# A change to a kernel

A Trainium2 kernel in raw Bass. Each change is traced through the code before it is run; then its result is given, and at the end why.

## The inputs

From the reference program:

~~~python
kernel_name = 'mk_xattn_ffn_d2_seqx_r8_f35d84'
~~~

The reference program's inputs, by name, type and shape:

~~~text
x: float32 [32, 128, 128]
ctx_1024: float32 [32, 77, 128]
L0_xattn_Wq: float32 [128, 128]
L0_xattn_bq: float32 [128]
L0_xattn_Wk: float32 [128, 128]
L0_xattn_bk: float32 [128]
L0_xattn_Wv: float32 [128, 128]
L0_xattn_bv: float32 [128]
L0_xattn_Wo: float32 [128, 128]
L0_xattn_bo: float32 [128]
L0_ffn_Wg: float32 [128, 16]
L0_ffn_w1: float32 [16, 128, 512]
L0_ffn_w2: float32 [16, 512, 128]
L1_ffn_W_up: float32 [512, 128]
L1_ffn_W_down: float32 [128, 512]
L1_ffn_W_q: float32 [512, 128]
L1_ffn_keys: float32 [4, 64, 2, 64]
L1_ffn_down_embed: float32 [512, 128]
L1_ffn_up_embed: float32 [512, 128]
~~~

## The kernel

This version passes the check below. Parts that the changes do not touch are left out, as marked.

~~~python
from contextlib import ExitStack
import numpy as np
import concourse.bass as bass
from concourse import mybir
F32 = mybir.dt.float32
BF16 = mybir.dt.bfloat16
U32 = mybir.dt.uint32
ALU = mybir.AluOpType
ACT = mybir.ActivationFunctionType
AXX = mybir.AxisListType.X
P = 128
D = 128
NT = 32
BT = 4
TT = 2 * BT
NB = NT // BT
NI = NB // 2
# ... lines 18 to 54 left out
def program(nc, a):
    with ExitStack() as ctx:
        def sb(name, shape, dt=F32):
            return ctx.enter_context(nc.sbuf_tensor(f"{name}_sb", shape, dt))
        def sem(name):
            return ctx.enter_context(nc.semaphore(name))
        bank = [ctx.enter_context(nc.psum_tensor(f"bank{n}", [P, 512], F32)) for n in range(8)]
        two = range(2)
        x_all = sb("x_all", [P, NT, D])
        ctx_nat = sb("ctx_nat", [TK, NT, D])
        ctx_t = sb("ctx_t", [P, NT, TK])
        ident = sb("ident", [P, P])
        head_mask = sb("head_mask", [P, KA])
        before = sb("before", [P, P], BF16)
        ones_bf = sb("ones_bf", [P, P], BF16)
        ones_row = sb("ones_row", [1, P])
# ... lines 71 to 77 stand in the diff
        zeros = arena[:, 2, 0:1024]
        he = [arena[:, 0, p * FC * CAP:(p + 1) * FC * CAP].rearrange("p (c s) -> p c s", c=FC) for p in two]
        xe = [arena[:, 1, b * CAP:(b + 1) * CAP].rearrange("p (s d) -> p s d", s=2) for b in range(NBUF)]
        xe_t = [arena[:, 1, (NBUF + p) * CAP:(NBUF + p + 1) * CAP] for p in two]
        ye = [arena[:, 1, (NBUF + 2 + p) * CAP:(NBUF + 3 + p) * CAP].rearrange("p (s d) -> p s d", s=2) for p in two]
        xh_t = [arena[:, 3, p * BT * P:(p + 1) * BT * P].rearrange("p (b t) -> p b t", b=BT) for p in two]
        wq = sb("wq", [P, D])
        wk_t = sb("wk_t", [P, D])
        wv_t = sb("wv_t", [P, D])
        wo_t = sb("wo_t", [P, D])
        bq = sb("bq", [P, 1])
        bk = sb("bk", [P, 1])
        bv = sb("bv", [P, 1])
        bo_rows = sb("bo_rows", [KA, D])
        wg = sb("wg", [P, NE])
        w_up_t = sb("w_up_t", [P, F])
        w_down_t = sb("w_down_t", [P, FC, D])
        down_t = sb("down_t", [P, PE_N])
        up_e = sb("up_e", [P, FC, D])
        wq1 = sb("wq1", [P, HP, D])
        keys1 = sb("keys1", [P, HP, NK])
# ... lines 99 to 112 stand in the diff
        vm = [sb(f"vm{p}", [P, BT, KA]) for p in two]
        gk = [sb(f"gk{p}", [P, BT, KA]) for p in two]
        ck = [sb(f"ck{p}", [1, BT, KA]) for p in two]
        uv = [sb(f"uv{p}", [KA, BT, D]) for p in two]
        smax = [sb(f"smax{p}", [P, BT * HEADS_A]) for p in two]
        ssum = [sb(f"ssum{p}", [P, BT * HEADS_A]) for p in two]
        attn = [sb(f"attn{p}", [P, BT, KA]) for p in two]
        attn_t = [sb(f"attn_t{p}", [KA, BT, P]) for p in two]
        xh = [sb(f"xh{p}", [P, BT, D]) for p in two]
        logit = sb("logit", [P, TT, NE])
        lmax = sb("lmax", [P, TT, 8])
        lidx = sb("lidx", [P, TT, 8], U32)
        lexp = sb("lexp", [P, TT, NE])
        lsum = sb("lsum", [P, TT])
        eidx = sb("eidx", [P, TT])
        onehot = sb("onehot", [P, TT, NE], BF16)
        ohsum = sb("ohsum", [P, NE])
        carry = sb("carry", [P, NE], BF16)
        place = sb("place", [P, TT, NE])
        loc = sb("loc", [P, TT])
        valid = sb("valid", [P, TT])
        slot = sb("slot", [P, TT])
        row_f = sb("row_f", [P, TT])
        scatter_row = sb("scatter_row", [P, TT], U32)
# ... lines 137 to 144 left out
        x3_t = sb("x3_t", [P, NT, P])
# ... lines 146 to 159 left out
        wts_kv, wts_a, wts_d, wts_z, ctx_in = map(sem, "wts_kv wts_a wts_d wts_z ctx_in".split())
# ... lines 161 to 165 left out
        (stat1_ready, rstd1_ready, stat2_ready, rstd2_ready, xn_ready, xnt_mm, xnt_ready, kv_mm, km_ready, vm_ready, g_mm, g_ready, u_mm, u_ready,
         sc_mm, shift_ready, exp_ready, attn_ready, at_mm, at_ready, o_mm, x1_ready, xh_ready, xht_mm, xht_ready,
         lg_mm, lshift_ready, lexp_ready, oh_ready, carry_ready, loc_mm, loc_read, rows_ready) = map(sem, (
            "stat1_ready rstd1_ready stat2_ready rstd2_ready xn_ready xnt_mm xnt_ready kv_mm km_ready vm_ready g_mm g_ready u_mm u_ready "
            "sc_mm shift_ready exp_ready attn_ready at_mm at_ready o_mm x1_ready xh_ready xht_mm xht_ready "
            "lg_mm lshift_ready lexp_ready oh_ready carry_ready loc_mm loc_read rows_ready").split())
# ... lines 172 to 175 left out
        xet_mm, xet_ready, h_mm, h_lo, h_hi, y_mm, y_ready = map(sem, "xet_mm xet_ready h_mm h_lo h_hi y_mm y_ready".split())
# ... lines 177 to 179 left out
        (x2_ready, cstat2_ready, crstd2_ready, cstat3_ready, crstd3_ready, cxn_ready, cxnt_mm, cxnt_ready, csc_mm, cmax_ready, cexp_ready, cpt_mm,
         cpt_ready, co_mm, x3_ready) = map(sem, (
            "x2_ready cstat2_ready crstd2_ready cstat3_ready crstd3_ready cxn_ready cxnt_mm cxnt_ready csc_mm cmax_ready cexp_ready cpt_mm "
            "cpt_ready co_mm x3_ready").split())
        (down_mm, xt3_mm, xt3_ready, cxh_ready, sim_mm, sim_ready, score_mm, score_ready, up_mm, h1_ready, near_ready, vv_ready,
         best_ready, bexp_ready, pp_ready, masked_ready, weigh_dve, weigh_pool, silu_ready, tail_ready, wt_mm,
         out_mm, x4_ready) = map(sem, (
            "down_mm xt3_mm xt3_ready cxh_ready sim_mm sim_ready score_mm score_ready up_mm h1_ready near_ready vv_ready "
            "best_ready bexp_ready pp_ready masked_ready weigh_dve weigh_pool silu_ready tail_ready wt_mm "
            "out_mm x4_ready").split())
# ... lines 190 to 193 left out
        def load_expert(eng, e, b):
            eng.dma_start(w1[b][:, :], a["w1"][bass.ds(e, 1), :, :].rearrange("o m f -> m (o f)")).then_inc(w_in[b], 16)
            eng.dma_start(w2[b][:, :, :], a["w2"][bass.ds(e, 1), :, :].rearrange("o (c f) m -> f (o c) m", c=FC)
# ... lines 197 to 202 left out
        def hold(eng, s, value):
            eng.wait_ge(s, value)
            eng.sem_inc(held, 1)
        @block.sync
        def _(sp):
            begin(sp, (*x_in, *xe_in, *y_out, *xt_in), 16)
            def load_blocks(i):
                for p in two:
                    sp.wait_ge(x_in[p], 16 + 32 * i)
                    sp.dma_start(x_all[:, bass.ds(i * TT + p * BT, BT), :],
                                 x_rows[:, bass.ds(i * TT + p * BT, BT), :]).then_inc(x_in[p], 16)
                    sp.dma_start(ctx_t[:, bass.ds(i * TT + p * BT, BT), :],
                                 a["ctx_t"][:, bass.ds(i * TT + p * BT, BT), :]).then_inc(x_in[p], 16)
# ... lines 216 to 222 left out
            for t, src in ((w_up_t[:, :], a["w_up_t"]), (w_down_t[:, :, :], a["w_down_t"].rearrange("(c i) d -> i c d", c=FC)),
                           (down_t[:, :], a["down_t"]), (up_e[:, :, :], a["up_e"].rearrange("(c i) d -> i c d", c=FC))):
                sp.dma_start(t, src).then_inc(wts_d, 16)
            with sp.Fori(2, NI) as i:
                load_blocks(i)
            for p in two:
                sp.wait_ge(scattered[p], 16 * BT * NI)
            def load_slots(i, b):
                sp.wait_ge(xe_in[b], 16 + 16 * i)
                sp.dma_start(xe[b][:, :, :],
                             a["slots"][bass.ds(i * NBUF * CAP + b * CAP, CAP), :].rearrange("(s p) d -> p s d", p=P)
                             ).then_inc(xe_in[b], 16)
            def experts(i, more):
                for b in range(NBUF):
# ... lines 237 to 240 left out
                    sp.dma_start(a["made"][bass.ds(i * NBUF * CAP + b * CAP, CAP), :].rearrange("(s p) d -> p s d", p=P),
# ... lines 242 to 249 left out
            def load_d(i):
                for p in two:
                    sp.wait_ge(up_mm, 1 + 2 * i)
                    sp.wait_ge(xt_in[p], 16 + 16 * i)
                    sp.dma_start(xt[p][:, :], x3_t[:, bass.ds(i * 2 + p, 1), :].rearrange("d o t -> d (o t)")
                                 ).then_inc(xt_in[p], 16)
            def store_d(i):
                for p in two:
                    sp.wait_ge(x4_ready, 1 + 2 * i + p + 1)
                    sp.dma_start(out_rows[:, bass.ds(i * 2 + p, 1), :],
                                 x_all[:, bass.ds(i * 2 + p, 1), :]).then_inc(stored[p], 16)
            sp.wait_ge(xt3_ready, 1 + NB)
# ... lines 262 to 271 left out
        def _(pool):
# ... lines 273 to 283 left out
            step(pool.memset(minus_half[:, :], -0.5))
            step(pool.memset(ones_row[:, :], 1.0))
            pool.nop().then_inc(consts, 1)
            step(pool.memset(before[:, :], 1.0))
            step(pool.affine_select(out=before[:, :], in_=before[:, :], compare_op=ALU.is_ge, fill=0.0, base=-1,
                                    pattern=[[1, P]], channel_multiplier=-1))
            step(pool.memset(ones_bf[:, :], 1.0))
            step(pool.memset(causal[:, :], 0.0))
            step(pool.affine_select(out=causal[:, :], in_=causal[:, :], compare_op=ALU.is_ge, fill=MASKED, base=0,
                                    pattern=[[-1, TK]], channel_multiplier=1))
            step(pool.iota(iota_e[:, :], [[1, NE]], 0, 0, True))
            step(pool.iota(dump_row[:, :], [[P, NT]], DUMP, 1, True))
            step(pool.memset(carry[:, :], 0.0))
# ... lines 297 to 310 stand in the diff
                    for t in range(BT):
                        pool.indirect_dma_start(out=a["slots"], out_offset=bass.IndirectOffsetOnAxis(
                            ap=scatter_row[:, p * BT + t:p * BT + t + 1], axis=0), in_=xh[p][:, t, :], in_offset=None
                        ).then_inc(scattered[p], 16)
                for p in two:
                    pool.wait_ge(scattered[p], 16 * BT * j + 16 * BT)
                pool.sem_inc(xh_free, 1)
            roots1(0)
            step(pool.memset(zeros, 0.0))
            for n in range(4):
                pool.dma_start(a["slots"][n * 1024:(n + 1) * 1024, :].rearrange("(p r) d -> p (r d)", p=P),
                               zeros).then_inc(zeroed, 16)
            roots1(1)
            roots2(0)
            pool.wait_ge(zeroed, 64)
# ... lines 326 to 335 stand in the diff
            def gathers(i, p, first=False):
                if not first:
                    pool.wait_ge(x2_ready, 2 * i + p)
                pool.tensor_copy(made_row[p][:, :], gather_row[:, bass.ds(i * TT + p * BT, BT)]).then_inc(made_row_ready, 1)
                hold(pool, made_row_ready, 2 * i + p + 1)
                for t in range(BT):
                    pool.indirect_dma_start(out=yg[p][:, t, :], out_offset=None, in_=a["made"],
                                            in_offset=bass.IndirectOffsetOnAxis(
# ... lines 344 to 354 stand in the diff
            for p in two:
                gathers(1, p)
            with pool.Fori(0, NI - 2) as i:
                step.turn()
                gathers(i + 2, 0)
                roots_c2(i + 1)
                gathers(i + 2, 1)
                roots_c3(i)
            roots_c2(NI - 1)
            roots_c3(NI - 2)
            roots_c3(NI - 1)
            def sums(i):
                for p in two:
                    pool.wait_ge(near_ready, 2 * i + p + 1)
                    pool.tensor_tensor(vv[p][:, :, 0:DENSE].rearrange("p h (i j) -> p h i j", i=XI),
                                       near[p][:, :, 2 * TOP:3 * TOP].unsqueeze(3).broadcast_to([P, HP, XI, NK]),
                                       sim_y[p][:, :, :].unsqueeze(2).broadcast_to([P, HP, XI, NK]),
                                       ALU.add).then_inc(vv_ready, 1)
# ... lines 373 to 385 left out
        def _(act):
            begin(act, (wt_ready[1], at_ready, xet_ready, cpt_ready, score_ready, h1_ready, xt3_ready))
            for t, name in ((wk_t, "wk_t"), (wv_t, "wv_t")):
                act.dma_start(t[:, :], a[name]).then_inc(wts_kv, 16)
            for t, src in ((bk[:, :], a["bk"].rearrange("(e o) -> e o", o=1)), (bv[:, :], a["bv"].rearrange("(e o) -> e o", o=1))):
                act.dma_start(t, src).then_inc(wts_kv, 16)
            for t, src in ((wq[:, :], a["wq"]), (wo_t[:, :], a["wo_t"]), (bq[:, :], a["bq"].rearrange("(e o) -> e o", o=1)),
                           (wg[:, :], a["wg"]),
                           (bo_rows[:, :], a["bo"].rearrange("(o e) -> o e", o=1).broadcast_to([KA, D]))):
                act.dma_start(t, src).then_inc(wts_a, 16)
            def copy(done, dst, src):
                act.activation(dst, src, ACT.Copy).then_inc(done, 1)
# ... lines 398 to 409 stand in the diff
                        act.wait_ge(xnt_mm, 2 * i + p + 1)
                        copy(xnt_ready, xn_t[p][:, :, :], bank[4 * p + 2][:, :].rearrange("p (b t) -> p b t", b=BT))
                    for p in two:
                        act.wait_ge(g_mm, 2 * i + p + 1)
                        act.activation(gk[p][:, :, :], bank[4 * p + 1][:, 0:BT * KA].rearrange("p (b k) -> p b k", b=BT), ACT.Copy)
# ... lines 415 to 423 stand in the diff
                        act.activation(attn[p][:, :, :], attn[p][:, :, :], ACT.Exp, scale=DH ** -0.5).then_inc(exp_ready, 1)
                    if j is not None:
                        act.wait_ge(xht_mm, 2 * j + p + 1)
                        copy(xht_ready, xh_t[p], bank[4 * p + 2][:, :].rearrange("p (b t) -> p b t", b=BT))
                if i is not None:
                    for p in two:
                        act.wait_ge(at_mm, 2 * i + p + 1)
                        copy(at_ready, attn_t[p][:, :, :], bank[4 * p + 3][0:KA, :].rearrange("p (b t) -> p b t", b=BT))
                if j is not None:
                    act.wait_ge(lshift_ready, j + 1)
# ... lines 434 to 438 left out
            with act.Fori(1, NI - 1) as i:
                turn(i, i - 1, True)
            turn(NI - 1, NI - 2, False)
            turn(None, NI - 1, False)
            with act.Fori(0, NE // NBUF) as i:
                def slots_out(b):
                    act.wait_ge(h_mm, 1 + NBUF * i + max(b - 1, 0))
                    act.wait_ge(xet_mm, 1 + NBUF * i + b + 1)
                    copy(xet_ready, xe_t[b % 2][:, :], bank[b % 2][:, 0:CAP])
                def relu_lo(b):
                    act.wait_ge(y_mm, 1 + NBUF * i + max(b - 1, 0))
                    act.wait_ge(h_mm, 1 + NBUF * i + b + 1)
                    act.activation(he[b % 2][:, 0:2, :], bank[2 + 2 * (b % 2)][:, :].rearrange("p (c s) -> p c s", c=2),
                                   ACT.Relu).then_inc(h_lo, 1)
                slots_out(0)
                slots_out(1)
                for b in range(NBUF):
                    relu_lo(b)
# ... lines 457 to 487 stand in the diff
                turn(i, i - 1, True)
            turn(NI - 1, NI - 2, False)
            turn(None, NI - 1, False)
            def front(i):
                for p in two:
                    act.wait_ge(sim_mm, 2 * i + p + 1)
                    both = bank[4 * p + 1][:, :].rearrange("p (s h k) -> p s h k", s=2, h=HP)
                    act.activation(sim_x[p][:, :, 2 * TOP:], both[:, 0], ACT.Copy)
                    copy(sim_ready, sim_y[p][:, :, :], both[:, 1])
            def hidden(i):
# ... lines 498 to 502 left out
            def silus(j, p):
# ... lines 504 to 506 left out
                for h in range(HD, HP):
                    ins = act.activation(pp[p][:, h, :], pp[p][:, h, :], ACT.Silu, scale=bsum[p][:, h:h + 1])
                ins.then_inc(silu_ready, 1)
            def score_out(i, p):
                act.wait_ge(score_mm, 2 * i + p + 1)
                act.activation(score[p][:, 0:PE_N], bank[4 * p + 2][:, :], ACT.Copy)
                copy(score_ready, score[p][:, PE_N:WIDE], bank[4 * p + 2][:, PE_N - 1:PE_N].broadcast_to([P, SUMS]))
# ... lines 514 to 518 left out
            def turn(i, j):
                if i is not None:
                    front(i)
                for p in two:
                    if j is not None:
                        silus(j, p)
                    if i is not None and p == 0:
                        score_out(i, 0)
                        hidden(i)
                for p in two:
                    if j is not None:
# ... lines 530 to 533 left out
                    if i is not None:
# ... lines 535 to 542 left out
        def _(pe):
            begin(pe, (xet_mm, h_mm, y_mm, up_mm, down_mm))
            pe.wait_ge(consts, 1)
            def keys_values(i):
                for p in two:
                    pe.wait_ge(x_in[p], 16 + 32 * i + 32)
                    if i is not FIRST:
                        pe.wait_ge(shift_ready, 2 * i - 2 + p + 1)
                    kv = bank[4 * p][:, :].rearrange("p (v b k) -> p v b k", v=2, b=BT)
                    pe.matmul(kv[:, 0], wk_t[:, :], ctx_t[:, bass.ds(i * 2 * BT + p * BT, BT), 0:KA], start=True, stop=True)
                    pe.matmul(kv[:, 1], wv_t[:, :], ctx_t[:, bass.ds(i * 2 * BT + p * BT, BT), 0:KA], start=True, stop=True).then_inc(kv_mm, 1)
            def scores(i):
                for p in two:
                    pe.wait_ge(km_ready, 2 * i + p + 1)
                    pe.wait_ge(x1_ready, 1 + 2 * i)
# ... lines 558 to 566 left out
                for p in two:
                    pe.wait_ge(xn_ready, 2 * i + p + 1)
                    if i is not FIRST:
                        pe.wait_ge(xnt_ready, 2 * i)
                        pe.wait_ge(loc_read, i)
                    for t in range(BT):
                        ins = pe.transpose(bank[4 * p + 2][:, t * P:(t + 1) * P], xn[p][:, t, :], ident[:, :])
# ... lines 574 to 583 left out
            def probabilities_t(i):
                for p in two:
                    pe.wait_ge(attn_ready, 2 * i + p + 1)
                    hold(pe, u_ready, 2 * i + p + 1)
# ... lines 588 to 590 left out
            def attention(i):
                for p in two:
                    pe.wait_ge(at_ready, 1 + 2 * i + p + 1)
                    for t in range(BT):
                        ins = pe.matmul(bank[4 * p + 1][:, t * D:(t + 1) * D], attn_t[p][:, t, :], uv[p][:, t, :], start=True, stop=True)
                    ins.then_inc(o_mm, 1)
            def tokens_t(j, last=False):
                for p in two:
                    pe.wait_ge(xh_ready, 2 * j + p + 1)
# ... lines 600 to 603 left out
                    for t in range(BT):
                        ins = pe.transpose(bank[4 * p + 2][:, t * P:(t + 1) * P], xh[p][:, t, :], ident[:, :])
# ... lines 606 to 613 left out
            def places(j):
                o = bank[2][:, 256:256 + TT * NE]
                pe.wait_ge(oh_ready, j + 1)
                pe.matmul(o, before[:, :], onehot[:, :, :], start=True, stop=False)
                for t in range(TT - 1):
                    left = TT - 1 - t
                    pe.matmul(o[:, (t + 1) * NE:].rearrange("p (b e) -> p b e", b=left), ones_bf[:, :],
                              onehot[:, t:t + 1, :].broadcast_to([P, left, NE]), start=False, stop=False)
                pe.wait_ge(carry_ready, 1 + j)
                pe.matmul(o.rearrange("p (b e) -> p b e", b=TT), ones_bf[:, :],
                          carry[:, :].unsqueeze(1).broadcast_to([P, TT, NE]), start=False, stop=True).then_inc(loc_mm, 1)
            FIRST = 0
            pe.wait_ge(wts_kv, 64)
            keys_values(FIRST)
            pe.wait_ge(consts, 2)
            pe.wait_ge(wts_a, 16 * 5)
            scores(FIRST)
            probabilities_t(FIRST)
            attention(FIRST)
            keys_values(1)
            def turn(i, more):
                scores(i)
# ... lines 636 to 643 stand in the diff
                turn(i, True)
            turn(NI - 1, False)
            pe.wait_ge(wts_z, 32)
            pe.wait_ge(x1_ready, 1 + NB)
            for s in two:
                for h in range(HP):
                    c, lo = s * 2 + h // 2, (h % 2) * NK
                    ins = pe.matmul(bank[1 + 4 * (h % 2)][:, c * NK:(c + 1) * NK], wq1[lo:lo + NK, c, :],
                                    keys1[lo:lo + NK, c, :], start=True, stop=True, skip_group_check=True)
                    ins.then_inc(z_mm, 1)
            tokens_t(NI - 1, last=True)
            logits(NI - 1)
            places(NI - 1)
            pe.wait_ge(z_ready, 2)
            pe.wait_ge(loc_read, 1 + NI)
# ... lines 659 to 693 left out
            def scores(i):
                for p in two:
                    pe.wait_ge(cxn_ready, 2 * i + p + 1)
                    if i is not FIRST:
                        pe.wait_ge(xt3_ready, 2 * i - 1)
                    for t in range(BT):
                        ins = pe.transpose(bank[4 * p][:, t * P:(t + 1) * P], xn[p][:, t, :], ident[:, :])
                    ins.then_inc(cxnt_mm, 1)
                for p in two:
                    pe.wait_ge(cxnt_ready, 2 * i + p + 1)
                    for t in range(BT):
                        ins = pe.matmul(bank[4 * p + 1][:, t * TK:(t + 1) * TK], xn_t[p][:, t, :],
                                        ctx_t[:, bass.ds(i * 2 * BT + p * BT + t, 1), :].rearrange("d o k -> d (o k)"),
                                        start=True, stop=True)
                    ins.then_inc(csc_mm, 1)
            def attention(i):
                for p in two:
                    hold(pe, cexp_ready, 2 * i + p + 1)
                    for t in range(BT):
                        ins = pe.transpose(bank[4 * p + 2][0:TK, t * P:(t + 1) * P], sc[p][:, t, :], ident[:, :])
                    ins.then_inc(cpt_mm, 1)
                for p in two:
                    pe.wait_ge(cpt_ready, 1 + 2 * i + p + 1)
                    pe.wait_ge(x3_ready, 1 + 2 * i)
                    for t in range(BT):
                        ins = pe.matmul(bank[4 * p + 3][:, t * D:(t + 1) * D], p_t[p][:, t, :],
                                        ctx_nat[:, bass.ds(i * 2 * BT + p * BT + t, 1), :].rearrange("k o d -> k (o d)"),
                                        start=True, stop=True)
                    ins.then_inc(co_mm, 1)
            def tokens_t(j, last=False):
                for p in two:
                    pe.wait_ge(cxh_ready, 2 * j + p + 1)
                    if last:
                        pe.wait_ge(xt3_ready, 1 + 2 * j)
                    else:
                        pe.wait_ge(cxnt_ready, 2 * j + 4)
                    for t in range(BT):
                        ins = pe.transpose(bank[4 * p][:, t * P:(t + 1) * P], xh[p][:, t, :], ident[:, :])
                    ins.then_inc(xt3_mm, 1)
            scores(FIRST)
# ... lines 734 to 741 stand in the diff
            pe.wait_ge(wts_d, 64)
            def keys_and_scores(i):
                for p in two:
                    pe.wait_ge(xt_in[p], 32 + 16 * i)
                    if i is not FIRST:
                        pe.wait_ge(sim_ready, 2 * i)
                        pe.wait_ge(wt_ready[p], i)
                    pe.matmul(bank[4 * p + 1][:, :], xt[p][:, :], z1[:, :], start=True, stop=True).then_inc(sim_mm, 1)
                for p in two:
                    pe.wait_ge(score_ready, 1 + 2 * i)
                    pe.matmul(bank[4 * p + 2][:, :], xt[p][:, :], down_t[:, :], start=True, stop=True).then_inc(score_mm, 1)
# ... lines 753 to 785 left out
                back(i - 1)
            down(NT // 2 - 1)
            back(NT // 2 - 1)
        @block.vector
        def _(dve):
            begin(dve, (wt_ready[0], loc_read, x1_ready, carry_ready, y_ready, x3_ready, x4_ready, x2_ready))
            step = Steps(dve, dve_steps)
            def blk(i, p):
                return bass.ds(i * 2 * BT + p * BT, BT)
            def tile(i, p, t):
# ... lines 796 to 816 stand in the diff
                    kv = bank[4 * p][:, :].rearrange("p (v b k) -> p v b k", v=2, b=BT)
                    for v, (dst, bias, done) in enumerate(((km, bk, km_ready), (vm, bv, vm_ready))):
                        dve.scalar_tensor_tensor(out=dst[p][:, :, :], in0=kv[:, v], scalar=bias[:, 0:1],
                                                 in1=head_mask[:, :].unsqueeze(1).broadcast_to([P, BT, KA]),
                                                 op0=ALU.add, op1=ALU.mult).then_inc(done, 1)
            def values(i):
                for p in two:
                    dve.wait_ge(u_mm, 2 * i + p + 1)
                    dve.scalar_tensor_tensor(out=uv[p][:, :, :], in0=bo_rows[:, :].unsqueeze(1).broadcast_to([KA, BT, D]),
                                             scalar=1.0 / HEADS_A,
                                             in1=bank[4 * p + 3][0:KA, :].rearrange("p (b d) -> p b d", b=BT),
                                             op0=ALU.mult, op1=ALU.add).then_inc(u_ready, 1)
            def shift(i, p):
                dve.wait_ge(sc_mm, 2 * i + p + 1)
                s = bank[4 * p][:, 0:BT * KA].rearrange("p (b j h) -> p b j h", b=BT, j=KJ)
                m = smax[p][:, :].rearrange("p (b h) -> p b h", b=BT)
                step(dve.tensor_reduce(m, s.rearrange("p b j h -> p b h j"), AXX, ALU.max))
                dve.tensor_tensor(attn[p][:, :, :].rearrange("p b (j h) -> p b j h", j=KJ), s,
                                  m.unsqueeze(2).broadcast_to([P, BT, KJ, HEADS_A]), ALU.subtract).then_inc(shift_ready, 1)
            def divide(i, p):
                dve.wait_ge(exp_ready, 2 * i + p + 1)
                s = attn[p][:, :, :].rearrange("p b (j h) -> p b j h", j=KJ)
                m = ssum[p][:, :].rearrange("p (b h) -> p b h", b=BT)
# ... lines 840 to 851 stand in the diff
                for t in range(TT):
                    ins = dve.max(lmax[:, t, :], logit[:, t, :])
                step(ins)
                dve.tensor_tensor(lexp[:, :, :], logit[:, :, :], lmax[:, :, 0:1].broadcast_to([P, TT, NE]),
                                  ALU.subtract).then_inc(lshift_ready, 1)
                for t in range(TT):
                    ins = dve.max_index(lidx[:, t, :], lmax[:, t, :], logit[:, t, :])
                step(ins)
                step(dve.tensor_copy(eidx[:, :], lidx[:, :, 0]))
                dve.tensor_tensor(onehot[:, :, :], iota_e[:, :].unsqueeze(1).broadcast_to([P, TT, NE]),
                                  eidx[:, :].unsqueeze(2).broadcast_to([P, TT, NE]), ALU.is_equal).then_inc(oh_ready, 1)
            def rows(j):
                tiles = bass.ds(j * TT, TT)
                dve.wait_ge(oh_ready, j + 1)
                dve.wait_ge(loc_mm, j + 1)
                summed = step.mark(dve.tensor_reduce(ohsum[:, :], onehot[:, :, :].rearrange("p b e -> p e b"), AXX, ALU.add))
                dve.tensor_tensor(place[:, :, :], onehot[:, :, :],
                                  bank[2][:, 256:256 + TT * NE].rearrange("p (b e) -> p b e", b=TT),
                                  ALU.mult).then_inc(loc_read, 1)
                step.need(summed)
                dve.tensor_tensor(carry[:, :], carry[:, :], ohsum[:, :], ALU.add).then_inc(carry_ready, 1)
                dve.wait_ge(loc_read, 1 + j + 1)
                step(dve.tensor_reduce(loc[:, :], place[:, :, :], AXX, ALU.add))
# ... lines 875 to 877 left out
                step(dve.scalar_tensor_tensor(out=slot[:, :], in0=eidx[:, :], scalar=float(CAP), in1=loc[:, :],
                                              op0=ALU.mult, op1=ALU.add))
# ... lines 880 to 882 left out
                dve.tensor_tensor(scatter_row[:, :], row_f[:, :], dump_row[:, tiles], ALU.add).then_inc(rows_ready, 1)
                dve.wait_ge(lexp_ready, j + 1)
                step(dve.tensor_reduce(lsum[:, :], lexp[:, :, :], AXX, ALU.add))
                step(dve.reciprocal(lsum[:, :], lsum[:, :]))
                step(dve.tensor_tensor(gate[:, tiles], lsum[:, :], valid[:, :], ALU.mult))
            def turn(i, j, more):
                step.turn()
                if i is not None:
                    keys_values(i)
                if more:
                    statistics1(i + 1, after=i)
                if i is not None:
                    values(i)
                    shift(i, 0)
                    shift(i, 1)
                    divide(i, 0)
# ... lines 899 to 909 stand in the diff
            dve.wait_ge(wts_a, 16 * 5)
            turn(0, None, True)
            with dve.Fori(1, NI - 1) as i:
                turn(i, i - 1, True)
            turn(NI - 1, NI - 2, False)
            dve.wait_ge(z_mm, 2 * HP)
            for r in two:
                dve.tensor_copy(z1[:, :].rearrange("p (c r k) -> p c r k", c=HP, r=2)[:, :, r],
                                bank[1 + 4 * r][:, 0:HP * NK].rearrange("p (c k) -> p c k", c=HP)).then_inc(z_ready, 1)
            turn(None, NI - 1, False)
# ... lines 920 to 931 left out
                relu_hi(1)
                for b in range(2, NBUF):
                    rows_out(b - 2)
                    relu_hi(b)
                rows_out(NBUF - 2)
                rows_out(NBUF - 1)
            def combine(i, p):
                dve.wait_ge(gathered[p], 16 * BT * i + 16 * BT)
                for t in range(BT):
                    ins = dve.scalar_tensor_tensor(out=x_tile(i, p, t), in0=yg[p][:, t, :], scalar=gate[:, tile(i, p, t)],
# ... lines 942 to 955 stand in the diff
                dve.wait_ge(csc_mm, 2 * i + p + 1)
                step(dve.scalar_tensor_tensor(out=sc[p][:, :, :],
                                              in0=bank[4 * p + 1][:, 0:BT * TK].rearrange("p (b k) -> p b k", b=BT),
                                              scalar=D ** -0.5, in1=causal[:, :].unsqueeze(1).broadcast_to([P, BT, TK]),
                                              op0=ALU.mult, op1=ALU.add))
                dve.tensor_reduce(cmax[p][:, :], sc[p][:, :, :], AXX, ALU.max, negate=True).then_inc(cmax_ready, 1)
            def add_attention(i):
                for p in two:
                    dve.wait_ge(cexp_ready, 2 * i + p + 1)
                    step(dve.reciprocal(csum[p][:, :], csum[p][:, :]))
                for p in two:
                    dve.wait_ge(co_mm, 2 * i + p + 1)
                    for t in range(BT):
# ... lines 969 to 987 stand in the diff
            combined_statistics(0)
            turn(0, None, True)
# ... lines 990 to 995 stand in the diff
                    return dve.scalar_tensor_tensor(out=pp[p][:, h, :], in0=vv[p][:, h, :], scalar=best[p][:, h, TOP - 1:TOP],
                                                    in1=pp[p][:, h, :], op0=ALU.is_ge, op1=ALU.mult)
                dve.wait_ge(pp_ready, 2 * j + p + 1)
                for h in range(HD, HP):
                    ins = mask(h)
                ins.then_inc(masked_ready, 1)
                summed = step.mark(dve.tensor_reduce(bsum[p][:, :], bexp[p][:, :, :], AXX, ALU.add))
                for h in range(HD):
                    ins = mask(h)
                masked = step.mark(ins)
# ... lines 1006 to 1013 left out
            def tails(j, p):
                dve.wait_ge(silu_ready, 2 * j + p + 1)
                step(dve.tensor_reduce(tail[p][:, :], pp[p][:, :, DENSE:WIDE], mybir.AxisListType.XY, ALU.add))
                dve.tensor_tensor(pp[p][:, 0, PE_N - 1:PE_N], pp[p][:, 0, PE_N - 1:PE_N], tail[p][:, :], ALU.add
# ... lines 1018 to 1021 left out
            def near_tops(i, p):
                hold(dve, sim_ready, 2 * i + p + 1)
# ... lines 1024 to 1032 left out
                step(dve.tensor_tensor(most[p][:, :], sim_x[p][:, :, 0], top_y[p][:, :, 0], ALU.add))
# ... lines 1034 to 1036 left out
            def best_pairs(i, p):
                dve.wait_ge(near_ready, 2 * i + p + 1)
                for dst, at in ((pair[p][:, :, :], 0), (vv[p][:, :, DENSE:WIDE], TOP)):
                    dve.tensor_tensor(dst[:, :, 0:TOP], near[p][:, :, at:at + 1].broadcast_to([P, HP, TOP]), top_y[p][:, :, :], ALU.add)
                    ins = dve.tensor_tensor(dst[:, :, TOP:SUMS].rearrange("p h (r c) -> p h r c", c=LATE),
                                            near[p][:, :, at + 1:at + TOP].unsqueeze(3).broadcast_to([P, HP, TOP - 1, LATE]),
                                            top_y[p][:, :, 0:LATE].unsqueeze(2).broadcast_to([P, HP, TOP - 1, LATE]), ALU.add)
# ... lines 1044 to 1047 left out
            def turn(i, j):
                step.turn()
                if i is not None:
                    near_tops(i, 0)
                    best_pairs(i, 0)
                if j is not None:
                    tails(j, 0)
                if i is not None:
                    near_tops(i, 1)
                if j is not None:
                    tails(j, 1)
                if i is not None:
                    best_pairs(i, 1)
                if j is not None:
                    weights_out(j)
                if i is not None:
                    masks(i, 0)
                if j is not None:
                    for p in two:
                        dve.wait_ge(out_mm, 2 * j + p + 1)
                        xs = x_all[:, bass.ds(2 * j + p, 1), :].rearrange("p o d -> p (o d)")
                        dve.tensor_tensor(xs, xs, bank[4 * p + 3][:, 0:D], ALU.add).then_inc(x4_ready, 1)
                if i is not None:
# ... lines 1071 to 1097 left out
~~~

## The check

Each version is built for the chip and then run in the instruction-level simulator with its race detector on. The run must end, and the outputs must be finite and agree with the reference within bounds. A version can fail by a data race, a semaphore race, a deadlock, NaN or inf, wrong values, a read of memory that it has not written, or a refusal by the build. The simulator fills memory that was never written with NaN and refuses most reads of bytes that still belong to an earlier tile. The race detector takes semaphore waits and drains, with what follows from them, as order. Queue order serves between TensorE's matmuls and transposes, except in the row-tile case below; on another engine it does not order a compute instruction's write after an earlier compute instruction's read, whatever the distance. It also counts as data races, when nothing orders them, two engines on one PSUM bank and 32-partition quadrant, reads included; two matmuls from different row tiles of one tiling mode into one bank and quadrant; and two Pool instructions in which different Q7 cores both read or both write the same 16 partitions, the cores being counted from each operand's start partition. A wait on an engine's compute instruction covers its earlier compute instructions. Most reads of SBUF or PSUM bytes last written under another tensor's name are refused, padding included.

## Change 1, to the kernel above

~~~diff
--- before.py
+++ after.py
@@ -71,7 +71,7 @@
         causal = sb("causal", [P, TK])
         iota_e = sb("iota_e", [P, NE])
         dump_row = sb("dump_row", [P, NT])
-        minus_half = sb("minus_half", [P, BT])
+        minus_half = sb("minus_half", [P, TT])
         arena = sb("arena", [P, 4, HP * WIDE])
         vv = [arena[:, p, :].rearrange("p (h w) -> p h w", h=HP) for p in two]
         pp = [arena[:, 2 + p, :].rearrange("p (h w) -> p h w", h=HP) for p in two]
@@ -99,14 +99,9 @@
         z1 = sb("z1", [P, 2 * HP * NK])
         gate = sb("gate", [P, NT])
         gather_row = sb("gather_row", [P, NT])
-        bn = [sb(f"bn{p}", [P, BT, 6]) for p in two]
-        mv = [sb(f"mv{p}", [P, BT, 2]) for p in two]
-        ve = [sb(f"ve{p}", [P, BT]) for p in two]
-        rstd = [sb(f"rstd{p}", [P, BT]) for p in two]
-        mv2 = [sb(f"mv2_{p}", [P, BT, 2]) for p in two]
-        ve2 = [sb(f"ve2_{p}", [P, BT]) for p in two]
-        rstd2 = [sb(f"rstd2_{p}", [P, BT]) for p in two]
-        nm, nm2, nb, nb2 = ([sb(f"{n}_{p}", [P, BT]) for p in two] for n in ("nm", "nm2", "nb", "nb2"))
+        bn = sb("bn", [P, TT, 6])
+        mv, mv2 = sb("mv", [P, TT, 2]), sb("mv2", [P, TT, 2])
+        ve, rstd, nm, nb, ve2, rstd2, nm2, nb2 = (sb(n, [P, TT]) for n in "ve rstd nm nb ve2 rstd2 nm2 nb2".split())
         xn = [sb(f"xn{p}", [P, BT, D]) for p in two]
         xn_t = [sb(f"xn_t{p}", [P, BT, P]) for p in two]
         km = [sb(f"km{p}", [P, BT, KA]) for p in two]
@@ -297,14 +292,12 @@
             pool.nop().then_inc(consts, 1)
             def root(ready, dst, src, less_mean, bias, done):
                 pool.wait_ge(*ready)
-                step(pool.tensor_tensor(dst, src, minus_half[:, 0:BT], ALU.pow))
+                step(pool.tensor_tensor(dst, src, minus_half[:, :], ALU.pow))
                 pool.tensor_tensor(bias, less_mean, dst, ALU.mult).then_inc(done, 1)
             def roots1(i):
-                for p in two:
-                    root((stat1_ready, 2 * i + p + 1), rstd[p][:, :], ve[p][:, :], nm[p][:, :], nb[p][:, :], rstd1_ready)
+                root((stat1_ready, i + 1), rstd[:, :], ve[:, :], nm[:, :], nb[:, :], rstd1_ready)
             def roots2(i):
-                for p in two:
-                    root((stat2_ready, 2 * i + p + 1), rstd2[p][:, :], ve2[p][:, :], nm2[p][:, :], nb2[p][:, :], rstd2_ready)
+                root((stat2_ready, i + 1), rstd2[:, :], ve2[:, :], nm2[:, :], nb2[:, :], rstd2_ready)
             def scatters(j):
                 hold(pool, rows_ready, j + 1)
                 for p in two:
@@ -326,10 +319,10 @@
             with pool.Fori(1, NI - 1) as i:
                 step.turn()
                 roots1(i + 1)
+                roots2(i)
                 scatters(i - 1)
-                roots2(i)
+            roots2(NI - 1)
             scatters(NI - 2)
-            roots2(NI - 1)
             scatters(NI - 1)
             for p in two:
                 pool.wait_ge(y_out[p], 16 + 16 * (NE // 2))
@@ -344,11 +337,9 @@
                         ap=made_row[p][:, t:t + 1], axis=0)
                     ).then_inc(gathered[p], 16)
             def roots_c2(i):
-                for p in two:
-                    root((cstat2_ready, 2 * i + p + 1), rstd[p][:, :], ve[p][:, :], nm[p][:, :], nb[p][:, :], crstd2_ready)
+                root((cstat2_ready, i + 1), rstd[:, :], ve[:, :], nm[:, :], nb[:, :], crstd2_ready)
             def roots_c3(i):
-                for p in two:
-                    root((cstat3_ready, 2 * i + p + 1), rstd2[p][:, :], ve2[p][:, :], nm2[p][:, :], nb2[p][:, :], crstd3_ready)
+                root((cstat3_ready, i + 1), rstd2[:, :], ve2[:, :], nm2[:, :], nb2[:, :], crstd3_ready)
             for p in two:
                 gathers(0, p, first=True)
             roots_c2(0)
@@ -398,12 +389,12 @@
             def normalise(i, p, dst, scale, bias, done):
                 for t in range(BT):
                     ins = act.activation(dst[:, t, :], x_all[:, bass.ds(i * TT + p * BT + t, 1), :].rearrange("p o d -> p (o d)"),
-                                         ACT.Identity, bias=bias[:, t:t + 1], scale=scale[:, t:t + 1])
+                                         ACT.Identity, bias=bias[:, p * BT + t:p * BT + t + 1], scale=scale[:, p * BT + t:p * BT + t + 1])
                 ins.then_inc(done, 1)
             def tokens(i):
-                for p in two:
-                    act.wait_ge(rstd1_ready, 2 * i + p + 1)
-                    normalise(i, p, xn[p], rstd[p], nb[p], xn_ready)
+                act.wait_ge(rstd1_ready, i + 1)
+                for p in two:
+                    normalise(i, p, xn[p], rstd, nb, xn_ready)
             def turn(i, j, more):
                 if i is not None:
                     for p in two:
@@ -415,9 +406,9 @@
                         copy(g_ready, ck[p][:, :, :], bank[4 * p + 1][0:1, BT * KA:2 * BT * KA].rearrange("p (b k) -> p b k", b=BT))
                 if j is not None:
                     act.wait_ge(xh_free, 1 + j)
+                    act.wait_ge(rstd2_ready, j + 1)
                     for p in two:
-                        act.wait_ge(rstd2_ready, 2 * j + p + 1)
-                        normalise(j, p, xh[p], rstd2[p], nb2[p], xh_ready)
+                        normalise(j, p, xh[p], rstd2, nb2, xh_ready)
                 for p in two:
                     if i is not None:
                         act.wait_ge(shift_ready, 2 * i + p + 1)
@@ -457,31 +448,31 @@
                     if b + 2 < NBUF:
                         slots_out(b + 2)
             def tokens(i):
-                for p in two:
-                    act.wait_ge(crstd2_ready, 2 * i + p + 1)
-                    normalise(i, p, xn[p], rstd[p], nb[p], cxn_ready)
+                act.wait_ge(crstd2_ready, i + 1)
+                for p in two:
+                    normalise(i, p, xn[p], rstd, nb, cxn_ready)
             def turn(i, j, more):
                 if i is not None:
                     for p in two:
                         act.wait_ge(cxnt_mm, 2 * i + p + 1)
                         copy(cxnt_ready, xn_t[p][:, :, :], bank[4 * p][:, :].rearrange("p (b t) -> p b t", b=BT))
-                for p in two:
-                    if i is not None:
+                if i is not None:
+                    for p in two:
                         act.wait_ge(cmax_ready, 2 * i + p + 1)
                         for t in range(BT):
                             ins = act.activation(sc[p][:, t, :], sc[p][:, t, :], ACT.Exp, bias=cmax[p][:, t:t + 1],
                                                  accum_out=csum[p][:, t:t + 1])
                         ins.then_inc(cexp_ready, 1)
-                    if j is not None:
-                        act.wait_ge(xt3_mm, 2 * j + p + 1)
-                        copy(xt3_ready, x3_t[:, bass.ds(j * 2 * BT + p * BT, BT), :],
-                             bank[4 * p][:, :].rearrange("p (b t) -> p b t", b=BT))
-                if i is not None:
                     for p in two:
                         act.wait_ge(cpt_mm, 2 * i + p + 1)
                         copy(cpt_ready, p_t[p][:, :, :], bank[4 * p + 2][0:TK, :].rearrange("p (b t) -> p b t", b=BT))
                 if more:
                     tokens(i + 1)
+                if j is not None:
+                    for p in two:
+                        act.wait_ge(xt3_mm, 2 * j + p + 1)
+                        copy(xt3_ready, x3_t[:, bass.ds(j * TT + p * BT, BT), :],
+                             bank[4 * p][:, :].rearrange("p (b t) -> p b t", b=BT))
             tokens(0)
             turn(0, None, True)
             with act.Fori(1, NI - 1) as i:
@@ -636,8 +627,8 @@
                 tokens_t(i - 1)
                 logits(i - 1)
                 probabilities_t(i)
+                places(i - 1)
                 attention(i)
-                places(i - 1)
                 if more:
                     keys_values(i + 1)
             with pe.Fori(1, NI - 1) as i:
@@ -734,8 +725,8 @@
             attention(FIRST)
             with pe.Fori(1, NI) as i:
                 scores(i)
+                attention(i)
                 tokens_t(i - 1)
-                attention(i)
             tokens_t(NI - 1, last=True)
             pe.wait_ge(xt3_ready, 1 + NB)
             pe.wait_ge(x3_ready, 1 + NB)
@@ -796,21 +787,22 @@
                 return bass.ds(i * 2 * BT + p * BT + t, 1)
             def x_tile(i, p, t):
                 return x_all[:, tile(i, p, t), :].rearrange("p o d -> p (o d)")
-            def statistics(i, p, done, mv, ve, nm):
-                for t in range(BT):
-                    ins = dve.bn_stats(bn[p][:, t, :], x_tile(i, p, t))
+            def statistics(i, done, mv, ve, nm):
+                for p in two:
+                    for t in range(BT):
+                        ins = dve.bn_stats(bn[:, p * BT + t, :], x_tile(i, p, t))
                 step(ins)
-                for t in range(BT):
-                    ins = dve.bn_aggr(mv[:, t, :], bn[p][:, t, :])
+                for t in range(TT):
+                    ins = dve.bn_aggr(mv[:, t, :], bn[:, t, :])
                 step(ins)
                 dve.tensor_scalar(nm[:, :], mv[:, :, 0], -1.0, None, ALU.mult)
                 dve.tensor_scalar(ve[:, :], mv[:, :, 1], EPS, None, ALU.add).then_inc(done, 1)
             def statistics1(i, after=None):
-                for p in two:
-                    if after is not None:
-                        dve.wait_ge(xn_ready, 2 * after + p + 1)
+                if after is not None:
+                    dve.wait_ge(xn_ready, 2 * after + 2)
+                for p in two:
                     hold(dve, x_in[p], 16 + 32 * i + 32)
-                    statistics(i, p, stat1_ready, mv[p], ve[p], nm[p])
+                statistics(i, stat1_ready, mv, ve, nm)
             def keys_values(i):
                 for p in two:
                     dve.wait_ge(kv_mm, 2 * i + p + 1)
@@ -840,12 +832,13 @@
                 step(dve.tensor_reduce(m, s.rearrange("p b j h -> p b h j"), AXX, ALU.add))
                 step(dve.reciprocal(ssum[p][:, :], ssum[p][:, :]))
                 dve.tensor_tensor(s, s, m.unsqueeze(2).broadcast_to([P, BT, KJ, HEADS_A]), ALU.mult).then_inc(attn_ready, 1)
-            def add_attention(i, p):
-                dve.wait_ge(o_mm, 2 * i + p + 1)
-                dve.tensor_tensor(x_all[:, blk(i, p), :], x_all[:, blk(i, p), :],
-                                  bank[4 * p + 1][:, :].rearrange("p (b d) -> p b d", b=BT), ALU.add).then_inc(x1_ready, 1)
-                hold(dve, x1_ready, 1 + 2 * i + p + 1)
-                statistics(i, p, stat2_ready, mv2[p], ve2[p], nm2[p])
+            def add_attention(i):
+                for p in two:
+                    dve.wait_ge(o_mm, 2 * i + p + 1)
+                    dve.tensor_tensor(x_all[:, blk(i, p), :], x_all[:, blk(i, p), :],
+                                      bank[4 * p + 1][:, :].rearrange("p (b d) -> p b d", b=BT), ALU.add).then_inc(x1_ready, 1)
+                hold(dve, x1_ready, 1 + 2 * i + 2)
+                statistics(i, stat2_ready, mv2, ve2, nm2)
             def choices(j):
                 dve.wait_ge(lg_mm, j + 1)
                 step(dve.tensor_copy(logit[:, :, :], bank[2][:, 0:TT * NE].rearrange("p (b e) -> p b e", b=TT)))
@@ -899,11 +892,9 @@
                     divide(i, 1)
                 if j is not None:
                     choices(j)
-                if i is not None:
-                    for p in two:
-                        add_attention(i, p)
-                if j is not None:
                     rows(j)
+                if i is not None:
+                    add_attention(i)
             statistics1(0)
             dve.wait_ge(consts, 2)
             dve.wait_ge(wts_kv, 64)
@@ -942,14 +933,14 @@
                                                    in1=x_tile(i, p, t), op0=ALU.mult, op1=ALU.add)
                 ins.then_inc(x2_ready, 1)
             def combined_statistics(i):
-                for p in two:
-                    hold(dve, x2_ready, 1 + 2 * i + p + 1)
-                    statistics(i, p, cstat2_ready, mv[p], ve[p], nm[p])
+                hold(dve, x2_ready, 1 + 2 * i + 2)
+                statistics(i, cstat2_ready, mv, ve, nm)
             def last_tokens(j):
-                for p in two:
-                    dve.wait_ge(crstd3_ready, 2 * j + p + 1)
-                    for t in range(BT):
-                        ins = dve.tensor_scalar(xh[p][:, t, :], x_tile(j, p, t), mv2[p][:, t, 0:1], rstd2[p][:, t:t + 1],
+                dve.wait_ge(crstd3_ready, j + 1)
+                for p in two:
+                    for t in range(BT):
+                        n = p * BT + t
+                        ins = dve.tensor_scalar(xh[p][:, t, :], x_tile(j, p, t), mv2[:, n, 0:1], rstd2[:, n:n + 1],
                                                 ALU.subtract, ALU.mult)
                     ins.then_inc(cxh_ready, 1)
             def maximum(i, p):
@@ -969,19 +960,18 @@
                         ins = dve.scalar_tensor_tensor(out=x_tile(i, p, t), in0=bank[4 * p + 3][:, t * D:(t + 1) * D],
                                                        scalar=csum[p][:, t:t + 1], in1=x_tile(i, p, t), op0=ALU.mult, op1=ALU.add)
                     ins.then_inc(x3_ready, 1)
-                for p in two:
-                    hold(dve, x3_ready, 1 + 2 * i + p + 1)
-                    statistics(i, p, cstat3_ready, mv2[p], ve2[p], nm2[p])
+                hold(dve, x3_ready, 1 + 2 * i + 2)
+                statistics(i, cstat3_ready, mv2, ve2, nm2)
             def turn(i, j, more):
                 step.turn()
-                if j is not None:
-                    last_tokens(j)
                 for p in two:
                     if more:
                         combine(i + 1, p)
                     maximum(i, p)
                 if more:
                     combined_statistics(i + 1)
+                if j is not None:
+                    last_tokens(j)
                 add_attention(i)
             for p in two:
                 combine(0, p)
@@ -990,6 +980,7 @@
             with dve.Fori(1, NI - 1) as i:
                 turn(i, i - 1, True)
             turn(NI - 1, NI - 2, False)
+            dve.wait_ge(xt3_mm, 2 * (NI - 1))
             last_tokens(NI - 1)
             def masks(j, p):
                 def mask(h):
~~~

### Trace

1. The hunks in order.
- `minus_half` grows from [P,4] to [P,8].
- `bn`, `mv`, `ve`, `rstd`, `nm`, `nb` and the second set become single [P,8,...] tensors.
- Pool `root` runs once per turn. The eight stat/rstd semaphores therefore count one per turn.
- In the Pool phase 1 loop, `roots2(i)` comes before `scatters(i - 1)`.
- ACT `normalise` indexes `p * BT + t`, and its waits are once per turn.
- In ACT phase 3, the `xt3` copies move behind `tokens(i + 1)`.
- In PE phase 1, `places(i-1)` precedes `attention(i)`. In PE phase 3, `attention(i)` precedes `tokens_t(i-1)`.
- DVE `statistics` covers both halves. `rows(j)` moves before `add_attention(i)`, and `last_tokens(j)` moves from the start of the turn to just before `add_attention(i)`.
- One wait is added: `dve.wait_ge(xt3_mm, 2 * (NI - 1))`.

2. Shapes and space. NT=32, BT=4, TT=8, NI=4. `tensor_tensor(dst, src, minus_half[:, :], ALU.pow)` has [P,8] on all three operands, and `memset(minus_half[:, :])` fills all eight columns. The statistics bytes are two times four columns before and eight after, with one `bn` of 8x6 floats for two of 4x6. Growth is 16 bytes for `minus_half`. Columns `p*BT+t` run 0..7. `bn_stats` writes columns 0..7 before `bn_aggr` reads them, with `step(ins)` between. The Steps class is among the omitted lines; its bare call is used everywhere as increment plus wait.

3. Counts for phase 1. `stat1_ready` reaches i+1 after `statistics1(i)`, and `roots1(i)` waits for i+1. `rstd1_ready` i+1 is what `tokens(i)` waits for. `stat2_ready` i+1 and `rstd2_ready` j+1 match likewise. `nm` carries no increment, but `ve` follows it on the same engine and a wait covers earlier instructions. The counts agree.

4. Can `statistics1(i+1)` overwrite `ve`, `nm` or `mv` while Pool still reads turn i? It waits `xn_ready, 2 * after + 2`. ACT's `xn_ready` follows `rstd1_ready` i+1, which follows Pool's two reads, which follow DVE's own `mv` reads. At i=0 that is xn_ready 2. The same wait proves ACT has finished with `rstd` and `nb`, so `roots1(i+1)`, which waits for the later stat1, cannot overwrite them early.

5. Can `roots2(i)` overwrite `rstd2`/`nb2` while ACT normalises j=i-1? `stat2_ready` i+1 comes from `add_attention(i)`, after `choices(i-1)`, which waits `lg_mm` i. The logits follow `tokens_t(i-1)`, which waits both `xh_ready`, so ACT's reads are over. The same chain covers `ve2`, `nm2` and `mv2` being rewritten after `roots2(i-1)`. For i=0 there is no earlier reader. For i=3, j=2 the chain is identical.

6. Phase 1 cycle search for middle turn i=2.
- DVE: `choices(1)`, `rows(1)`, `add_attention(2)`.
- PE: logits(1), `probabilities_t(2)`, `places(1)`, `attention(2)`.
- `places(1)` needs `oh_ready` 2 from choices and `carry_ready` 2, which is initial 1 plus rows(0).
- `rows(1)` needs `loc_mm` 2 and `lexp_ready` 2. ACT reaches the latter after its `at_mm` copies, fed by `probabilities_t(2)`, which is ahead of places. Nothing there waits for `attention(2)`.
- Pool: `roots1(3)`, `roots2(2)`, `scatters(1)`. `roots2(2)` waits for the end of DVE turn 2.
- Does DVE or ACT turn 2 need `scatters(1)`? ACT turn 2 has j=1 and waits `xh_free` 2, read as initial 1 plus scatters(0), done in Pool iteration 1. The `begin` call holding the initial is omitted. ACT turn 3 wants 3, which `scatters(1)` gives.
- Tail: `roots2(3)` needs turn 3, then `scatters(2)` gives xh_free 4 for `turn(None, 3)`. No cycle.

7. Does earlier `rows(j)` overwrite `scatter_row` under the DMAs of scatters(j-1)? `choices(j)` waits `lg_mm`, behind `xh_ready` of j, behind ACT's `xh_free, 1 + j`. That is raised only after Pool's waits on `scattered`. The buffer is free.

8. PSUM in phase 1. `places` writes bank 2 columns 256 on, `attention` banks 1 and 5, and `keys_values` banks 0 and 4. DVE's choices read of bank 2 ended before `oh_ready`. The rows read of bank 2 can overlap only attention or keys_values, on other banks. The next `scores(i+1)` transposes into bank 2 wait `loc_read, i+1`, initial 1 plus rows 0..i-1. Closed.

9. Phase 3 PE/ACT with i=1. `scores(1)` waits `xt3_ready` 1, the initial. ACT copies `xn_t`, giving `cxnt_ready` 4. `attention(1)` needs `cexp_ready` and `cpt_ready`, both ahead of any xt3 copy in ACT's turn. `tokens_t(0)` waits `cxnt_ready` 4, so banks 0 and 4 have been read out. ACT then runs `tokens(2)`, waiting `crstd2_ready` 3, then the xt3 copies, giving `xt3_ready` 3. `scores(2)` waits 2*2-1=3, precisely those copies. For the end, `tokens_t(3, last)` waits 7: copies 0..2 plus the initial. `xn` is rewritten by tokens(2) only after ACT saw `cxnt_mm` of turn 1.

10. Phase 3 DVE and Pool. In turn 1: combine(2), maximum(1), stats2(2), `last_tokens(0)` waiting `crstd3_ready` 1, then add_attention(1). Pool's iteration 0 gives `roots_c3(0)` after gathers(2,0), needing x2_ready 4; `roots_c2(1)`, needing cstat2 2; and gathers(2,1), needing 5. All come from DVE turn 0, where combine(1) and statistics(1) stand. Turn 3 wants crstd3 3, given by `roots_c3(2)` after the loop. No cycle.

11. Reuse of `ve`, `nm`, `rstd` in phase 3. `combined_statistics(i+1)` follows `maximum(i, 1)`, which waits `csc_mm` 2i+2. That follows cxn_ready, crstd2 and Pool's reads. Pool's next `rstd` write is behind cstat2, so also behind ACT's reads.

12. `last_tokens(i-1)` reads `mv2` and `rstd2`, now right before `add_attention(i)`, whose statistics rewrite `mv2`. DVE queue order does not protect a write after a read. `hold(dve, x3_ready, 1 + 2 * i + 2)` waits on a later DVE instruction, which covers the earlier reads. Pool's `roots_c3(i)` rewrites `rstd2` behind `cstat3_ready` i+1, likewise later than those reads. Pool's own reads of `ve2` for i-1 precede crstd3 i, which `last_tokens` waited for.

13. `last_tokens(j)` writes `xh`, which PE's `tokens_t(j-1)` reads. In turn i=j+1, DVE has passed `csc_mm` of i. PE issues `tokens_t(i-2)` at the end of iteration i-1, before those score matmuls, so the wait covers it. After the last turn no further maximum precedes `last_tokens(3)`. There the added wait asks xt3_mm 6, which is tokens_t(0..2) at two each. `xt3_mm` is not in PE's `begin` list, so it starts at 0. The final `tokens_t(3)` needs `cxh_ready` 7 and 8, so 6 can be reached without it.

14. Other moved neighbours. ACT's exp for p=1 waits its own cmax. `p_t` is rewritten after `cpt_mm` of i, which is behind attention(i-1) on PE. Bank 4p+3 is guarded by `x3_ready, 1 + 2 * i`. `sc` and `csum` of i are rewritten only after DVE's co_mm wait and reads of i-1. `held` is only incremented in the printed lines; any reader would be in omitted ones.

15. Weighing. No fault was found. The riskiest access is the `xh` rewrite in the final `last_tokens(NI-1)` against PE's transposes of NI-2, closed by `dve.wait_ge(xt3_mm, 2 * (NI - 1))`. Next is the `mv2` rewrite, closed by the hold on `x3_ready`. What remains is the omitted lines. The forecast is a pass.

Verdict before the run: it passes the check (chance of passing: 89 in 100).

### Result

The version passed the check.

## Why change 1 passed

A near version failed with a data race:

~~~text
RaceCondition: Single-core race (core 0)
WRITE(xh0_sb) without proper synchronization with prior op READ(xh0_sb) which is PE instruction #701, but this WRITE is only synchronized with PE instructions through #700.
Prior Instruction I-2153 :  PE Matmult wait:S[cxnt_ready]>=R[PE_tmp_2150] out=[dt.float32@bank0_set:[[512, 128], [1, 128]]] in=[dt.float32@ident_sb_set:[[128, 128], [1, 128]], dt.float32@xh0_sb_set:[[512, 128], [1, 128]]] start_tensor_calc=True stop_tensor_calc=True is_transpose=True tile_size=(128, 128) tile_position=(0, 0) 
[cut]
~~~

From that version to this one:

~~~diff
--- before.py
+++ after.py
@@ -981,4 +981,5 @@
                 turn(i, i - 1, True)
             turn(NI - 1, NI - 2, False)
+            dve.wait_ge(xt3_mm, 2 * (NI - 1))
             last_tokens(NI - 1)
             def masks(j, p):
~~~

The place most likely to break is the last `last_tokens(NI - 1)`, which rewrites `xh`. The change puts `tokens_t(i - 1)` after `attention(i)` on PE. When DVE finishes `turn(NI - 1, NI - 2, False)`, its waits on `co_mm` cover PE only through `attention(3)`. The transposes of `tokens_t(2)`, which read `xh`, come after that.

Inside the loop, `maximum(i, p)` waits for `csc_mm`. Those matmuls are issued after `tokens_t(i - 2)`, so `last_tokens(i - 1)` is safe. No such wait follows the last turn. The line `dve.wait_ge(xt3_mm, 2 * (NI - 1))` asks for 6, two increments from each of `tokens_t(0)` to `tokens_t(2)`, and so covers the last reads.

The near version lacks just that line. Its message names a write of `xh0_sb` against PE instruction #701, a transpose reading `xh0_sb` into bank 0, with PE covered only through #700. #701 is likely the first transpose of `tokens_t(2)` and #700 likely the last matmul of `attention(3)`.

The wait cannot hang: `tokens_t(2)` needs `cxh_ready` 6, which `last_tokens(2)` gives within the preceding turn.

The deciding rule comes from the check: a write by one engine after another's read needs a semaphore wait covering that read. The message shows it applied.

On a chip. No chip run of this version is shown, and a pass in the simulator leaves that open.

The trace in hindsight. Step 13 decided it: it separates the loop, covered by `csc_mm`, from the tail, covered by the added wait, and its count of 6 holds. Step 6 rested on the left-out initial value of `xh_free`, step 2 on the left-out Steps class, and parts of steps 5 and 8 on left-out lines of `tokens_t` and `logits`. The pass settles these for the simulator. The near run confirms that the tail wait is needed.

To carry over. When a consumer is moved later on its engine, recheck each rewrite of its source buffer, and treat the call after the loop separately, since the loop's covering wait may not precede it.
